# A change to a kernel

A Trainium2 kernel in Tile for eight cores. Each change is traced through the code before it is run; then its result is given, and at the end why.

## The inputs

From the reference program:

~~~python
kernel_name = 'mk_macaron_d1_jaxref_r8_5bdc24'
~~~

The reference program's inputs, by name, type and shape, before any split over the cores:

~~~text
L0_attn_x: bfloat16 [1, 2048, 256]
L0_attn_Wq: bfloat16 [256, 256]
L0_attn_Wk: bfloat16 [256, 256]
L0_attn_Wv: bfloat16 [256, 256]
L0_attn_Wo: bfloat16 [256, 256]
L0_ffn_gate_w: bfloat16 [64, 256]
L0_ffn_w_gate: bfloat16 [64, 96, 256]
L0_ffn_w_up: bfloat16 [64, 96, 256]
L0_ffn_w_down: bfloat16 [64, 256, 96]
~~~

## The kernel

This version passes the check below. Parts that the changes do not touch are left out, as marked.

~~~python
# ... lines 1 to 4 stand in the diff
F32 = mybir.dt.float32
BF16 = mybir.dt.bfloat16
AF = mybir.ActivationFunctionType
ALU = mybir.AluOpType
GROUPS = [list(range(8))]
# ... lines 10 to 16 stand in the diff
    e = ("core_a", "core_b", "hbm")
    return {
        "L0_ffn_w_gate": (e, None, None),
        "L0_ffn_w_up": (e, None, None),
        "L0_ffn_w_down": (e, None, None),
    }
def kernel(tc, ins, outs):
    nc = tc.nc
    PSUM = bass.MemoryType.PSUM
    x = ins["L0_attn_x"]
    out = outs[0]
    pid_sp = nc.sync.partition_id()
    pid_act = nc.scalar.partition_id()
    ident_np = np.eye(128, dtype=np.float32)
    sel_np = np.zeros((128, 4, 128), np.float32)
    for p in range(128):
        for c in range(4):
            sel_np[32 * c + p // 16, c, p] = 0.25
    low_np = np.zeros((128, 128), np.float32)
    for k in range(128):
        for m in range(128):
            if k % 32 < 8 and m % 32 == k % 32 and k // 32 < m // 32:
                low_np[k, m] = 1.0
# ... lines 40 to 47 stand in the diff
    sum_np = np.zeros((128, 4, OWN), np.float32)
    for p in range(128):
        for b in range(4):
            sum_np[p, b, 4 * (p % 16) + b] = 1.0
    seltri_d = nc.inline_tensor(np.concatenate([sel_np.reshape(128, 512), tri_np, sum_np.reshape(128, 256)], axis=1), name="seltri_const")
    from contextlib import ExitStack
    with ExitStack() as es:
# ... lines 55 to 60 stand in the diff
        for h in range(2):
            (nc.sync, nc.scalar)[h].dma_start(
                out=xpair[64 * h:64 * h + 64],
                in_=x[0].rearrange("(q h r i) d -> h i r q d", q=2, h=2, r=8)[h][:, bass.ds((pid_sp, pid_act)[h], 1), :, :].rearrange("i r q d -> i (r q) d"),
            )
        ident = cst.tile([128, 128], F32, name="ident")
        nc.gpsimd.dma_start(out=ident[:], in_=ident_d[:, :])
        gwn = cst.tile([E, D], BF16, name="gwn")
        nc.scalar.dma_start(out=gwn[:], in_=ins["L0_ffn_gate_w"][:, :])
        wgn = cst.tile([128, 6, D], BF16, name="wgn")
        nc.sync.dma_start(out=wgn[:], in_=ins["L0_ffn_w_gate"].rearrange("e f d -> (e f) d").rearrange("(p j) d -> p j d", j=6))
        wun = cst.tile([128, 6, D], BF16, name="wun")
        nc.scalar.dma_start(out=wun[:], in_=ins["L0_ffn_w_up"].rearrange("e f d -> (e f) d").rearrange("(p j) d -> p j d", j=6))
        low = cst.tile([128, 128], F32, name="low")
        nc.sync.dma_start(out=low[:], in_=low_d[:, :])
        seltri = cst.tile([128, 896], BF16, name="seltri")
        nc.gpsimd.dma_start(out=seltri[:], in_=seltri_d[:, :])
        sel = seltri[:, 0:512].rearrange("p (c m) -> p c m", c=4)
        tri = seltri[:, 512:640]
        summ = seltri[:, 640:896].rearrange("p (b m) -> p b m", b=4)
        wdn = cst.tile([128, 2, 8, F], BF16, name="wdn")
# ... lines 82 to 94 stand in the diff
            ))
            for t, nm in enumerate(["Wq", "Wk", "Wv", "Wo"]):
                ds.append(nc.sync.dma_start(out=wan[:, t], in_=ins["L0_attn_" + nm].rearrange("(k p) d -> p k d", p=128)))
            for d in ds:
                tc.add_manual_dep(d.ins, after.ins.name, mybir.DependencyInfo(mybir.DependencyClass.Sync, mybir.DependencyReason.DATA), reason="loads behind the first exchange")
        identb = cst.tile([128, 128], BF16, name="identb")
        nc.vector.tensor_copy(identb[:], ident[:])
        mhalf = cst.tile([128, 2], F32, name="mhalf")
        nc.vector.memset(mhalf[:], -0.5)
        ones = cst.tile([128, CH], BF16, name="ones")
        nc.vector.memset(ones[:], 1.0)
        gwT = cst.tile([128, 2, E], F32, name="gwT")
# ... lines 107 to 118 stand in the diff
            nc.vector.memset(qkvT[c][0:64, 2], 0.0)
        cr = [cst.tile([OWN, 8, 32], BF16, name=f"cr{c}") for c in range(NCH)]
        fr = [cst.tile([OWN, 8, D], BF16, name=f"fr{c}") for c in range(NCH)]
# ... lines 122 to 130 stand in the diff
            nc.vector.memset(V[c][:, :, :, 16:17], 1.0)
        x1 = cst.tile([OWN, NCH, D], F32, name="x1")
        x2 = cst.tile([OWN, NCH, D], F32, name="x2")
        cp = [0]
        def evac(o, i):
            cp[0] += 1
            if cp[0] % 2:
                nc.vector.tensor_copy(o, i)
            else:
                nc.scalar.copy(o, i)
        def prep_gate():
            p = mmtile([128, 2, E], BF16, "pgw")
            for k in range(2):
                nc.tensor.transpose(p[:, k, :], gwn[:, k * 128:(k + 1) * 128], identb[:E, :E])
            nc.vector.tensor_copy(gwT[:], p[:])
        def prep_gu(which):
            for j0 in range(0, 6, 2):
                for src, dst in (((wgn, wgT), (wun, wuT))[which],):
                    p = mmtile([128, 2, 2, 128], BF16, "pw")
                    for j in range(2):
                        for k in range(2):
                            nc.tensor.transpose(p[:, j, k, :], src[:, j0 + j, k * 128:(k + 1) * 128], identb[:])
                    nc.scalar.copy(dst[:, j0:j0 + 2], p[:])
        def prep_down():
            for j0 in range(0, 6, 2):
                p = mmtile([128, 2, D], BF16, "pd")
                for j in range(2):
                    for k in range(2):
                        v = wdn[:, k].rearrange("d e (a j) -> d e a j", j=6)[:, :, :, j0 + j]
                        nc.tensor.transpose(p[:, j, k * 128:(k + 1) * 128], v, identb[:])
                nc.vector.tensor_copy(wdT[:, j0:j0 + 2], p[:])
        def prep_attn():
            for t in range(4):
                for k in range(2):
                    p = mmtile([128, D], BF16, "pa")
                    for kk in range(2):
                        nc.tensor.transpose(p[:, kk * 128:(kk + 1) * 128], wan[:, t, kk, k * 128:(k + 1) * 128], identb[:])
                    yield
                    put = nc.scalar.copy if k else nc.vector.tensor_copy
# ... lines 170 to 182 stand in the diff
        cc = fast.enter_context(tc.collective(replica_groups=GROUPS, shared_outs=shared, sems=4 + 1 + 4 + 4 + 8 + 4 + 4 + 4 + 1, stream="all"))
        free = list(cc.sems)
        slow = []
        def send(*legs):
            if slow:
                with tc.collective(replica_groups=GROUPS, shared_outs=[leg[0] for leg in legs], sems=1, stream="slow") as one:
                    (s0,) = one.sems
                    tot = sum(one.remote_dma_broadcast_einops(dst, src, remote_sem=s0, **{kind: pat}) for dst, src, kind, pat in legs)
                    one.wait_inc(s0, tot, acquire=[leg[0] for leg in legs])
                return None
            s0 = free.pop()
            tot = 0
            for dst, src, kind, pat in legs:
                tot += cc.remote_dma_broadcast_einops(dst, src, remote_sem=s0, **{kind: pat})
            return s0, tot
# ... lines 198 to 201 left out
        sx, sw, sy, sq, sc_, sf = {}, {}, {}, {}, {}, {}
# ... lines 203 to 209 left out
        def layernorm(src, dst):
            st = wk.tile([OWN, 6], F32, name="bnst")
            nc.vector.bn_stats(st[:], src)
            mv = wk.tile([OWN, 2], F32, name="bnmv")
            nc.vector.bn_aggr(mv[:], st[:])
            rs = yield from rstd(mv[:, 1:2], OWN, 1)
            yield
            nc.vector.tensor_scalar(out=dst, in0=src, scalar1=mv[:, 0:1], scalar2=rs[:OWN, 0:1], op0=ALU.subtract, op1=ALU.mult)
        def finish(g):
            while True:
                try:
                    next(g)
                except StopIteration as e:
                    return e.value
        def topk(pl, n, q):
# ... lines 225 to 238 left out
            for a in range(q):
                nc.scalar.activation(ex[:n, a], lg[:n, a], AF.Exp, bias=nm[:n, a:a + 1], accum_out=sm[:n, a:a + 1])
# ... lines 241 to 244 left out
            nc.vector.tensor_tensor(mk[:n, :q], lg[:n, :q], rp[:n, :q], op=ALU.is_gt)
            yield
            nc.vector.reciprocal(rc[:n, :q], sm[:n, :q])
            for a in range(q):
                nc.vector.tensor_scalar(out=pr[:n, a], in0=ex[:n, a], scalar1=rc[:n, a:a + 1], scalar2=1e-30, op0=ALU.mult, op1=ALU.max)
            nc.vector.tensor_tensor(wt[:n, :q], pr[:n, :q], mk[:n, :q], op=ALU.mult)
            return wt
        wkp1 = cst.tile([128, CH], BF16, name="wkp1")
        xs1 = cst.tile([128, NCH, 2, OWN], BF16, name="xs1")
        def route1_a():
            st = wk.tile([128, 2, 6], F32, name="bnst2")
            mv = wk.tile([128, 2, 2], F32, name="bnmv2")
            for q in range(2):
                nc.vector.bn_stats(st[:, q], xpair[:, q])
            for q in range(2):
                nc.vector.bn_aggr(mv[:, q], st[:, q])
            rs = finish(rstd(mv[:, :, 1], 128, 2))
            for q in range(2):
                xn = wk.tile([128, D], F32, name="xn")
                nc.vector.tensor_scalar(out=xn[:], in0=xpair[:, q], scalar1=mv[:, q, 0:1], scalar2=rs[:, q:q + 1], op0=ALU.subtract, op1=ALU.mult)
                p = mmtile([128, 2, 128], F32, "pxt")
                for k in range(2):
                    nc.tensor.transpose(p[:, k, :], xn[:, k * 128:(k + 1) * 128], ident[:])
                (nc.scalar.copy, nc.vector.tensor_copy)[q](xs1[:, 2 * q:2 * q + 2], p[:].rearrange("p k (c i) -> p c k i", c=2))
                for c in (2 * q, 2 * q + 1):
                    sx[1, c] = send((xT[1, c][:], xs1[:, c].rearrange("p k i -> p (k i)"), "repeat", "R p f -> S p R f"))
                xf = wk.tile([128, 2, 128], F32, name="xf1")
                last = (nc.vector.tensor_copy, nc.scalar.copy)[q](xf[:], p[:])
# ... lines 273 to 275 left out
        def route1_b(xfs, meanwhile):
            pl = mmtile([128, 2, E], F32, "plg")
# ... lines 278 to 283 left out
            pw = mmtile([E, 2, 128], BF16, "pwt")
            for q in range(2):
                nc.tensor.transpose(pw[:, q], wt[:, q], identb[:])
            ws = cst.tile([E, NCH, OWN], BF16, name="ws1")
            nc.vector.tensor_copy(ws[:].rearrange("e (q h) i -> e q (h i)", q=2), pw[:])
            sw[1] = send(*[(wr1[32 * c:32 * c + 8], ws[:, c], "rearrange", "R (S e) i -> S e R i") for c in range(NCH)])
        def gate1():
            recv(sw[1], wr1[:])
            wrf = wr1[:].rearrange("e r i -> e (r i)")
            ind = wk.tile([128, CH], BF16, name="ind")
            nc.vector.tensor_single_scalar(ind[:], wrf, 0.0, op=ALU.is_gt)
            cs = wk.tile([128, CH], F32, name="th", bufs=2)
            nc.vector.tensor_tensor_scan(cs[:], ones[:], ind[:], initial=0.0, op0=ALU.mult, op1=ALU.add)
            pt = mmtile([128, 1], F32, "ptot")
            nc.tensor.matmul(pt[:], lhsT=low[:], rhs=cs[:, CH - 1:CH], start=True, stop=True)
            co = wk.tile([128, 1], F32, name="capoff")
            nc.vector.tensor_scalar(out=co[:], in0=pt[:], scalar1=-1.0, scalar2=float(CAP), op0=ALU.mult, op1=ALU.add)
            nc.vector.scalar_tensor_tensor(out=wkp1[:], in0=cs[:], scalar=co[:], in1=wrf, op0=ALU.is_le, op1=ALU.mult)
        def route3(c):
            xn = wk.tile([OWN, D], F32, name="xn3")
            yield from layernorm(x2[:, c, :], xn[:])
            yield
            p = mmtile([128, 2, OWN], F32, "pxt")
# ... lines 307 to 310 left out
            nc.scalar.copy(xs[:], p[:].rearrange("p a b -> p (a b)"))
            yield
            sx[3, c] = send((xT[3, c][:], xs[:], "repeat", "R p f -> S p R f"))
# ... lines 314 to 317 left out
            pl = mmtile([OWN, 1, E], F32, "plg")
            for k in range(2):
                nc.tensor.matmul(pl[:, 0], lhsT=xf[:, k, :], rhs=gwT[:, k, :], start=(k == 0), stop=(k == 1))
            yield
            wt = yield from topk(pl, OWN, 1)
            yield
            pw = mmtile([E, OWN], BF16, "pwt")
            nc.tensor.transpose(pw[:], wt[:OWN, 0], identb[:OWN, :OWN])
            yield
# ... lines 327 to 358 stand in the diff
                yield
            def tile(j):
                if j == 0:
                    recv(sx[st, c], xT[st, c][:])
                pg = mmtile([128, CH], F32, "pg")
                pu = mmtile([128, CH], F32, "pu")
                for dst, w in ((pg, wgT), (pu, wuT)):
                    for k in range(2):
                        nc.tensor.matmul(dst[:], lhsT=w[:, j, k, :], rhs=xT[st, c][:, :, k * OWN:(k + 1) * OWN], start=(k == 0), stop=(k == 1))
                yield
                a = wk.tile([128, CH], BF16, name="ha", bufs=7)
                if silu:
                    nc.scalar.activation(a[:], pg[:], AF.Silu)
                else:
                    th = wk.tile([128, CH], F32, name="th", bufs=2)
                    nc.scalar.activation(th[:], pg[:], AF.Tanh, scale=0.5)
                if j < late:
                    u = wk.tile([128, CH], BF16, name="hu", bufs=6)
                    nc.scalar.copy(u[:], pu[:])
                else:
                    u = pu
                yield
                b = None
                if j >= late:
                    b = wk.tile([128, CH], BF16, name="hb", bufs=4)
                    nc.vector.tensor_tensor(b[:], u[:], state["sc"][:], op=ALU.mult)
                    yield
                if not silu:
                    nc.vector.scalar_tensor_tensor(out=a[:], in0=th[:], scalar=1.0, in1=pg[:], op0=ALU.add, op1=ALU.mult)
                    if j < late:
                        yield
                if b is None:
# ... lines 391 to 397 stand in the diff
                for q in range(2):
                    yp = mmtile([128, 2, D], F32, "yp")
                    for j in range(6):
                        hv = hs[j][:].rearrange("p (s a b) -> p b s a", s=8, b=4)
                        for b in range(2):
                            nc.tensor.matmul(yp[:, b, :], lhsT=hv[:, 2 * q + b], rhs=wdT[:, j, :],
                                             start=(j == 0 and b == 0), stop=(j == 5), skip_group_check=True)
                    yield
                    nc.scalar.copy(ysend[:, 2 * q:2 * q + 2], yp[:])
                    yield
                sy[st, c] = send((yr[st, c][:], ysend[:], "rearrange", "R (S a) b d -> S (R a) b d"))
                yield
            g, sn, d = ("G", "S", "D") if st == 1 else ("g", "s", "d")
# ... lines 411 to 414 left out
        def reduce_y(st, c, last):
            recv(sy[st, c], yr[st, c][:])
            p = mmtile([OWN, D], F32, "pry")
            for b in range(4):
                nc.tensor.matmul(p[:], lhsT=summ[:, b, :], rhs=yr[st, c][:, b, :], start=(b == 0), stop=(b == 3 and not last))
            return p
        def post1(c):
            xn = wk.tile([OWN, D], BF16, name="xn2")
            src = x1[:, c, :]
            if not slow:
                p = reduce_y(1, c, True)
                nc.tensor.matmul(p[:], lhsT=identb[:OWN, :OWN], rhs=xown[:, c, :], start=False, stop=True)
                yield
                src = p[:]
                nc.scalar.copy(x1[:, c, :], p[:])
            yield from layernorm(src, xn[:])
            yield
            p = mmtile([128, 2, OWN], BF16, "pxt2")
            for k in range(2):
                nc.tensor.transpose(p[:, k, :], xn[:, k * 128:(k + 1) * 128], identb[:OWN, :OWN])
            yield
# ... lines 436 to 489 stand in the diff
            pvt = mmtile([128, 4, 64], BF16, "pvt")
            vf = qkvT[c][0:64, 2].rearrange("p r i -> p (r i)")
            for b in range(4):
                nc.tensor.transpose(pvt[:, b, :], vf[:, b * 128:(b + 1) * 128], identb[:64, :64])
            yield
            nc.vector.tensor_copy(V[c][:, :, :, 0:16], pvt[:].rearrange("p b (j a) -> p b j a", j=2)[:, :, :, 0:16])
            yield
        def attn(c):
# ... lines 498 to 500 left out
            def weights():
                for u in range(2 * (c + 1)):
                    cur = []
                    for n in range(2):
# ... lines 505 to 508 left out
                        for j in range(2):
                            g = 2 * n + j
                            sp = mmtile([128, CH], F32, "sp")
                            nc.tensor.matmul(sp[:, lo:], lhsT=kf[32 * g:32 * g + 16, kb * 128:(kb + 1) * 128], rhs=qf[32 * g:32 * g + 16, lo:], start=True, stop=True)
                            sps.append(sp)
                        cur.append((kc, kb, lo, sps))
                    yield
                    units[u] = []
                    for kc, kb, lo, sps in cur:
                        pts = []
                        for j in range(2):
                            pT = wk.tile([128, CH], BF16, name="pT", bufs=9)
                            nc.scalar.activation(pT[:, lo:], sps[j][:, lo:], AF.Exp, scale=0.25)
                            pts.append(pT)
                        yield
                        if kc == c:
                            for pT in pts:
                                nc.vector.tensor_tensor(pT[:, lo:lo + 128], pT[:, lo:lo + 128], tri, op=ALU.mult)
                                if kb == 1:
                                    nc.vector.memset(pT[:, 0:lo], 0.0)
                        units[u].append((kc, kb, lo, pts))
# ... lines 530 to 536 stand in the diff
                        for j in range(2):
                            pv4 = pts[j][:].rearrange("p (s a b) -> p b s a", s=8, b=4)
                            for b in range(4):
                                nc.tensor.matmul(o[16 * r0:, b, j, :], lhsT=pv4[:, b, r0:, :], rhs=V[kc][:, kb, j, :],
                                                 start=(u == 0 and i == 0 and j == 0 and b == 0), stop=(u == 2 * c + 1 and i == 1), skip_group_check=True)
                    yield
                den = o[:, :, :, 16].rearrange("p b j -> p (b j)")
                clip = wk.tile([128, 8], F32, name="clip")
                nc.vector.tensor_scalar(out=clip[:], in0=den, scalar1=DEN_LO, scalar2=DEN_HI, op0=ALU.max, op1=ALU.min)
                nc.vector.tensor_tensor(okay[:, c, 0:8], clip[:], den, op=ALU.is_equal)
                yield
                yield from attn_out(c, o, clip)
            return weights(), values()
        def attn_out(c, o, den):
            rc = wk.tile([128, 4, 2, 1], F32, name="rcp")
            nc.vector.reciprocal(rc[:].rearrange("p b j a -> p (b j a)"), den[:])
            cs = cst.tile([128, 4, 32], BF16, name=f"cs_{c}")
            nc.vector.tensor_tensor(cs[:].rearrange("p b (j a) -> p (b j) a", j=2), o[:].rearrange("p b j a -> p (b j) a")[:, :, 0:16],
                                    rc[:].rearrange("p b j a -> p (b j) a").to_broadcast([128, 8, 16]), op=ALU.mult)
            yield
            sc_[c] = send((cr[c][:], cs[:], "rearrange", "R (S a) b d -> S (a b) R d"))
            yield
        def verdict():
            p = mmtile([16, 40], F32, "pok")
            nc.tensor.matmul(p[:], lhsT=ones[:, 0:16], rhs=okay[:].rearrange("p c n -> p (c n)"), start=True, stop=True)
            yield
            mine = cst.tile([16, 4], BF16, name="mine")
            nc.vector.tensor_reduce(out=mine[:], in_=p[:].rearrange("p (a b) -> p a b", a=4), op=ALU.min, axis=mybir.AxisListType.X)
            yield
            verdict_sem.append(send((flags[:], mine[:], "repeat", "R p f -> S p R f")))
            yield
        def judge():
            recv(verdict_sem[0], flags[:])
            low_ = cst.tile([1, 1], F32, name="lowest")
            nc.vector.tensor_reduce(out=low_[:], in_=flags[0:1].rearrange("p r f -> p (r f)"), op=ALU.min, axis=mybir.AxisListType.X)
            bad = cst.tile([1, 1], mybir.dt.int32, name="bad")
            nc.vector.tensor_single_scalar(bad[:], low_[:], 127.5, op=ALU.is_lt)
# ... lines 574 to 580 stand in the diff
                    def scores(kc):
                        sp = mmtile([128, CH], F32, "sp")
                        nc.tensor.matmul(sp[:], lhsT=q, rhs=qkvT[kc][32 * j:32 * j + 16, 1].rearrange("p r i -> p (r i)"), start=True, stop=True)
                        if kc < c:
                            return sp
                        t = wk.tile([128, CH], F32, name="th")
                        nc.vector.tensor_copy(t[:], sp[:])
                        nc.gpsimd.affine_select(out=t[:], in_=t[:], pattern=[[-1, CH]], compare_op=ALU.is_ge, fill=-3.0e38, base=b, channel_multiplier=4)
                        return t
                    mx = wk.tile([128, NCH], F32, name="smx")
                    for kc in range(c + 1):
                        nc.vector.tensor_reduce(out=mx[:, kc:kc + 1], in_=scores(kc)[:], op=ALU.max, axis=mybir.AxisListType.X)
                    nm = wk.tile([128, 1], F32, name="snm")
                    nc.vector.tensor_reduce(out=nm[:], in_=mx[:, :c + 1], op=ALU.max, axis=mybir.AxisListType.X)
                    nc.vector.tensor_scalar_mul(nm[:], nm[:], -0.25)
                    for kc in range(c + 1):
                        pe = wk.tile([128, CH], BF16, name="pT", bufs=9)
                        nc.scalar.activation(pe[:], scores(kc)[:], AF.Exp, scale=0.25, bias=nm[:])
                        pp = mmtile([128, 4, 128], BF16, "spp")
                        for kb in range(4):
                            nc.tensor.transpose(pp[:, kb], pe[:, kb * 128:(kb + 1) * 128], identb[:])
                        pt = wk.tile([128, CH], BF16, name="pT", bufs=9)
                        nc.vector.tensor_copy(pt[:], pp[:].rearrange("p k q -> p (k q)"))
                        for kb in range(4):
                            nc.tensor.matmul(o[:, b, j, :], lhsT=pt[:, kb * 128:(kb + 1) * 128], rhs=V[kc][:, kb, j, :],
                                             start=(b == 0 and j == 0 and kc == 0 and kb == 0), stop=(kc == c and kb == 3), skip_group_check=True)
# ... lines 607 to 609 left out
        def post2(c):
            recv(sc_[c], cr[c][:])
            p = mmtile([128, 2, OWN], BF16, "pct")
            cf = cr[c][:].rearrange("p r d -> p (r d)")
            for k in range(2):
                nc.tensor.transpose(p[:, k, :], cf[:, k * 128:(k + 1) * 128], identb[:OWN, :OWN])
# ... lines 616 to 619 left out
            po = mmtile([OWN, D], F32, "po")
            for k in range(2):
                nc.tensor.matmul(po[:], lhsT=ct[:, k, :], rhs=woT[:, k, :], start=(k == 0), stop=(k == 1))
            yield
            nc.vector.tensor_tensor(x2[:, c, :], po[:], x1[:, c, :], op=ALU.add)
            yield from route3(c)
        def fin(c):
            p = reduce_y(3, c, False)
            yield
            fo = cst.tile([OWN, D], BF16, name=f"fo{c}")
            nc.vector.tensor_tensor(fo[:], p[:], x2[:, c, :], op=ALU.add)
            yield
            sf[c] = send((fr[c][:], fo[:], "repeat", "R p f -> S p R f"))
            recv(sf[c], fr[c][:])
            nc.sync.dma_start(out=out[0, c * CH:(c + 1) * CH, :].rearrange("(r i) d -> i r d", r=8), in_=fr[c][:])
# ... lines 635 to 642 stand in the diff
        with tc.manual_schedule(engines={ET.PE}):
            ra = route1_a()
            xfs = [next(ra)]
            xfs.append(next(ra))
            next(ra, None)
            prep_gate()
            prep_gu(0)
            rb = route1_b(xfs, lambda: prep_gu(1))
            next(rb)
            def early(*js):
                for j in js:
                    for _ in range(3):
                        next(stages[f"G0{j}"])
            early(0, 1)
            next(rb, None)
            prep_down()
            early(2, 3, 4)
            gate1()
# ... lines 661 to 685 stand in the diff
        fast.close()
        with tc.If(redo != 0):
            slow.append(True)
            for c in range(NCH):
                finish(post1(c))
            for c in range(NCH):
                attn_true_max(c)
                finish(post2(c))
            for c in range(NCH):
                for g in sorted((g for g in moe(3, c, False).items()), key=lambda kv: "sgd".index(kv[0][0])):
                    finish(g[1])
                finish(fin(c))
~~~

## The check

Each version is built for the chip and then run in the instruction-level simulator with its race detector on. The run must end, and the outputs must be finite and agree with the reference within bounds. A version can fail by a data race, a semaphore race, a deadlock, NaN or inf, wrong values, a read of memory that it has not written, or a refusal by the build. The simulator fills memory that was never written with NaN and refuses most reads of bytes that still belong to an earlier tile. Tile gives a tile its slot at its first write; tiles of one tag take their slots in the order in which the code first writes them, while other ready work may be reordered; a deadlock over slots is found when the kernel is built. The race detector takes semaphore waits and drains, with what follows from them, as order. Queue order serves between TensorE's matmuls and transposes, except in the row-tile case below; on another engine it does not order a compute instruction's write after an earlier compute instruction's read, whatever the distance. It also counts as data races, when nothing orders them, two engines on one PSUM bank and 32-partition quadrant, reads included; two matmuls from different row tiles of one tiling mode into one bank and quadrant; and two Pool instructions in which different Q7 cores both read or both write the same 16 partitions, the cores being counted from each operand's start partition. A wait on an engine's compute instruction covers its earlier compute instructions. Most reads of SBUF or PSUM bytes last written under another tensor's name are refused, padding included.

## Change 1, to the kernel above

~~~diff
--- before.py
+++ after.py
@@ -1,4 +1,5 @@
 import math
+import ml_dtypes
 import numpy as np
 import concourse.bass as bass
 from concourse import mybir
@@ -10,7 +11,7 @@
 S, D, E, F, H, DK = 2048, 256, 64, 96, 16, 16
 NCH, CH, OWN = 4, 512, 64
 CAP = 2 * S * 8 // E
-QMAX, KMAX = 560.0, 140.0
+NMAX = 16.0
 DEN_LO, DEN_HI = 1e-30, 1e34
 EPS = 1e-5
 def input_shard_spec():
@@ -40,8 +41,21 @@
     tri_np = np.triu(np.ones((128, 128), np.float32))
     inv = np.exp(-math.log(10000.0) * np.arange(0, DK, 2, dtype=np.float32) / DK).astype(np.float32)
     fr_np = np.arange(S, dtype=np.float32)[:, None] * inv[None, :]
-    rope_np = np.concatenate([np.cos(fr_np), -np.sin(fr_np), np.sin(fr_np)], axis=1).astype(np.float32)
-    rope_np = np.ascontiguousarray(rope_np.reshape(NCH, 8, OWN, 24))
+    ang = fr_np.reshape(NCH, 8, OWN, 8).transpose(1, 3, 0, 2)
+    rope_np = np.zeros((8, 8, 2, 8, NCH, 2, OWN), np.float32)
+    for o in range(2):
+        rope_np[:, :, o, :, :, 0] = np.cos(ang)[:, None]
+        rope_np[:, :, o, :, :, 1] = (np.sin(ang) if o else -np.sin(ang))[:, None]
+    rope_np = np.ascontiguousarray(rope_np.reshape(8, 128, NCH * 2 * OWN))
+    late_np = np.zeros((128, 768), np.float32)
+    for p in range(128):
+        late_np[p, 0:128] = np.arange(128) // 16 == p // 16
+        if p < 64:
+            m = np.arange(64)
+            late_np[p, 128:192] = (m % 8 == p % 8) & (p // 8 < m // 8)
+            late_np[p, 192:256] = m % 8 == p % 8
+            late_np[p, 256 + 128 * (p // 8 % 4):384 + 128 * (p // 8 % 4)] = 0.25 * (np.arange(128) // 16 == p % 8)
+    late_d = nc.inline_tensor(late_np.astype(ml_dtypes.bfloat16), name="late_const")
     ident_d = nc.inline_tensor(ident_np, name="ident_const")
     low_d = nc.inline_tensor(low_np, name="low_const")
     rope_d = nc.inline_tensor(rope_np, name="rope_const")
@@ -55,6 +69,14 @@
         cst = es.enter_context(tc.sbuf_pool(name="cst", bufs=1))
         wk = es.enter_context(tc.sbuf_pool(name="wk", bufs=2))
         ps = es.enter_context(tc.tile_pool(name="ps", bufs=1, space=PSUM))
+        acc = ps.tile([128, CH], F32, name="acc", tag="acc", bufs=1)
+        idle = acc[:, 256:512]
+        sums = acc[:, 0:136].rearrange("p (b j a) -> p b j a", b=4, j=2)
+        zero = cst.tile([128, 128], BF16, name="zero")
+        nc.gpsimd.memset(zero[:], 0.0)
+        nc.vector.memset(idle, 0.0)
+        def spin():
+            nc.tensor.matmul(idle, lhsT=zero[:], rhs=wgT[:, 0].rearrange("p k m -> p (k m)"), start=False, stop=True, skip_group_check=True)
         def mmtile(shape, dtype=F32, name="mm"):
             return ps.tile(shape, dtype, name=name, tag="mm", bufs=7)
         xpair = cst.tile([128, 2, D], BF16, name="xpair")
@@ -82,13 +104,18 @@
         for k in range(2):
             nc.sync.dma_start(out=wdn[:, k], in_=ins["L0_ffn_w_down"].rearrange("e (k d) f -> k d e f", k=2)[k])
         wan = cst.tile([128, 4, 2, D], BF16, name="wan")
-        rope = cst.tile([OWN, NCH, 24], F32, name="rope")
+        rope = cst.tile([128, NCH, 2, OWN], F32, name="rope")
+        late_c = cst.tile([128, 768], BF16, name="late_c")
+        hsum = late_c[:, 0:128]
+        below, same = late_c[:OWN, 128:192], late_c[:OWN, 192:256]
+        sel3 = late_c[:OWN, 256:768].rearrange("p (r m) -> p r m", r=4)
         xown = cst.tile([OWN, NCH, D], BF16, name="xown")
         def late_loads(after):
             ds = [nc.sync.dma_start(
-                out=rope[:],
-                in_=rope_d[:, :, :, :].rearrange("c r i k -> i r c k")[:, bass.ds(pid_sp, 1), :, :].rearrange("i r c k -> i (r c) k"),
+                out=rope[:].rearrange("p c v i -> p (c v i)"),
+                in_=rope_d[bass.ds(pid_sp, 1), :, :].rearrange("r p f -> p (r f)"),
             )]
+            ds.append(nc.sync.dma_start(out=late_c[:], in_=late_d[:, :]))
             ds.append(nc.sync.dma_start(
                 out=xown[:],
                 in_=x[0].rearrange("(c r i) d -> i r c d", c=NCH, r=8)[:, bass.ds(pid_sp, 1), :, :].rearrange("i r c d -> i (r c) d"),
@@ -107,12 +134,13 @@
         wgT = cst.tile([128, 6, 2, 128], BF16, name="wgT")
         wuT = cst.tile([128, 6, 2, 128], BF16, name="wuT")
         wdT = cst.tile([128, 6, D], BF16, name="wdT")
-        wqkvT = cst.tile([128, 2, 3, D], BF16, name="wqkvT")
+        wqkT = cst.tile([128, 2, 2, 2, 2, 128], BF16, name="wqkT")
+        wvT = cst.tile([128, 2, D], BF16, name="wvT")
         woT = cst.tile([128, 2, D], BF16, name="woT")
         xT = {(st, c): cst.tile([128, 8, 2 * OWN], BF16, name=f"xT{st}_{c}") for st in (1, 3) for c in range(NCH)}
         wr1 = cst.tile([128, 8, OWN], BF16, name="wr1")
         nc.vector.memset(wr1[:], 0.0)
-        wr3 = [cst.tile([8, 8, OWN], BF16, name=f"wr3_{c}") for c in range(NCH)]
+        wr3 = [cst.tile([64, OWN], BF16, name=f"wr3_{c}") for c in range(NCH)]
         yr = {(st, c): cst.tile([128, 4, D], BF16, name=f"yr{st}_{c}") for st in (1, 3) for c in range(NCH)}
         qkvT = [cst.tile([128, 3, 8, OWN], BF16, name=f"qkvT{c}") for c in range(NCH)]
         for c in range(NCH):
@@ -122,9 +150,9 @@
         flags = cst.tile([16, 8, 4], BF16, name="flags")
         okay = cst.tile([128, NCH, 10], BF16, name="okay")
         nc.vector.memset(okay[:], 1.0)
-        limit = cst.tile([OWN, 2], F32, name="limit")
-        nc.vector.memset(limit[:, 0:1], QMAX)
-        nc.vector.memset(limit[:, 1:2], KMAX)
+        minus = cst.tile([128, 1], F32, name="minus")
+        nc.vector.memset(minus[:], -1.0)
+        tots = cst.tile([64, NCH], BF16, name="tots")
         shared = [t[:] for t in [flags, *xT.values(), wr1, *wr3, *yr.values(), *qkvT, *cr, *fr]]
         V = [cst.tile([128, 4, 2, 17], BF16, name=f"V{c}") for c in range(NCH)]
         for c in range(NCH):
@@ -170,13 +198,15 @@
                     if t == 3:
                         put(woT[:, k], p[:])
                     else:
-                        o = wqkvT[:, k, t, :].rearrange("p (j s a) -> p j s a", j=2, s=8)
                         for j in range(2):
                             if t < 2:
-                                put(o[:, j].rearrange("p s (o m) -> p s o m", o=2),
-                                    p[:].rearrange("p (s j m o) -> p j s o m", s=8, j=2, o=2)[:, j])
+                                put(wqkT[:, k, t, j, 0].rearrange("p (s o m) -> p o s m", s=8, o=2), p[:].rearrange("p (s j m o) -> p j o s m", s=8, j=2, o=2)[:, j])
                             else:
-                                put(o[:, j], p[:].rearrange("p (s j a) -> p j s a", s=8, j=2)[:, j])
+                                put(wvT[:, k, 128 * j:128 * j + 128].rearrange("p (s a) -> p s a", s=8), p[:].rearrange("p (s j a) -> p j s a", s=8, j=2)[:, j])
+                        if t < 2:
+                            for o in range(2):
+                                a, b = (wqkT[:, k, t, :, v].rearrange("p j (s o m) -> p j s o m", s=8, o=2) for v in range(2))
+                                nc.gpsimd.tensor_copy(b[:, :, :, o], a[:, :, :, 1 - o])
                     yield
         fast = ExitStack()
         es.enter_context(fast)
@@ -327,32 +357,40 @@
             ws = cst.tile([E, OWN], BF16, name=f"ws3_{c}")
             nc.vector.tensor_copy(ws[:], pw[:])
             yield
-            sw[3, c] = send((wr3[c][:], ws[:], "rearrange", "R (S e) i -> S e R i"))
-            yield
-        cum = {}
+            sw[3, c] = send((wr3[c][:], ws[:], "rearrange", "R (S e) i -> S (R e) i"))
+            yield
         def gate3(c):
             recv(sw[3, c], wr3[c][:])
-            wrf = wr3[c][:].rearrange("e r i -> e (r i)")
-            ind = wk.tile([8, CH], BF16, name="ind3")
-            nc.vector.tensor_single_scalar(ind[:], wrf, 0.0, op=ALU.is_gt)
-            cs = wk.tile([8, CH], F32, name="cs3")
-            nc.vector.tensor_tensor_scan(cs[:], ones[:8], ind[:], initial=(0.0 if c == 0 else cum[c - 1][:, CH - 1:CH]), op0=ALU.mult, op1=ALU.add)
-            cum[c] = cs
-            wkp = wk.tile([8, CH], BF16, name="wkp3")
-            nc.vector.scalar_tensor_tensor(out=wkp[:], in0=cs[:], scalar=float(CAP), in1=wrf, op0=ALU.is_le, op1=ALU.mult)
+            ind = wk.tile([64, OWN], BF16, name="ind3")
+            nc.vector.tensor_single_scalar(ind[:], wr3[c][:], 0.0, op=ALU.is_gt)
+            cs = wk.tile([64, OWN], F32, name="cs3")
+            nc.vector.tensor_tensor_scan(cs[:], ones[:64, :OWN], ind[:], initial=0.0, op0=ALU.mult, op1=ALU.add)
+            nc.vector.tensor_copy(tots[:, c:c + 1], cs[:, OWN - 1:OWN])
+            yield
+            po = mmtile([64, 1], F32, "poff")
+            for n in range(c + 1):
+                nc.tensor.matmul(po[:], lhsT=below if n == c else same, rhs=tots[:, n:n + 1], start=(n == 0), stop=(n == c))
+            yield
+            thr = wk.tile([64, 1], F32, name="thr")
+            nc.vector.tensor_scalar(out=thr[:], in0=po[:], scalar1=-1.0, scalar2=float(CAP), op0=ALU.mult, op1=ALU.add)
+            wkp = wk.tile([64, OWN], BF16, name="wkp3")
+            nc.vector.scalar_tensor_tensor(out=wkp[:], in0=cs[:], scalar=thr[:, 0:1], in1=wr3[c][:], op0=ALU.is_le, op1=ALU.mult)
             return wkp
-        def moe(st, c, silu, late=0):
+        def moe(st, c, silu, late=0, on_dve=(1, 3, 5)):
             hs = {}
             state = {}
             def scores():
                 if st == 3:
-                    state["wkp"] = gate3(c)
+                    state["wkp"] = yield from gate3(c)
                     yield
                 psc = mmtile([128, CH], F32, "psc")
                 if st == 1:
                     nc.tensor.matmul(psc[:], lhsT=sel[:, c], rhs=wkp1[:], start=True, stop=True)
                 else:
-                    nc.tensor.matmul(psc[:], lhsT=sel[:8, 0], rhs=state["wkp"][:], start=True, stop=True)
+                    for r in range(4):
+                        for h in range(2):
+                            rows = slice(32 * h, 32 * h + 32)
+                            nc.tensor.matmul(psc[:, (4 * h + r) * OWN:(4 * h + r + 1) * OWN], lhsT=sel3[rows, r], rhs=state["wkp"][rows], start=True, stop=True)
                 yield
                 state["sc"] = wk.tile([128, CH], BF16, name="sc", bufs=4)
                 nc.scalar.activation(state["sc"][:], psc[:], AF.Copy, scale=2.0 if silu else 1.0)
@@ -391,7 +429,7 @@
                     b = wk.tile([128, CH], BF16, name="hb", bufs=4)
                     nc.vector.tensor_tensor(b[:], u[:], state["sc"][:], op=ALU.mult)
                 hs[j] = wk.tile([128, CH], BF16, name="h", bufs=9)
-                (nc.vector if j in ((1, 3, 5) if late else (3, 5)) else nc.gpsimd).tensor_tensor(hs[j][:], a[:], b[:], op=ALU.mult)
+                (nc.vector if j in on_dve else nc.gpsimd).tensor_tensor(hs[j][:], a[:], b[:], op=ALU.mult)
                 yield
             def down():
                 ysend = cst.tile([128, 4, D], BF16, name=f"ysend{c}")
@@ -436,54 +474,46 @@
             xt = wk.tile([128, 2, OWN], BF16, name="xt2")
             nc.vector.tensor_copy(xt[:], p[:])
             yield
-            pqk = mmtile([OWN, 2 * D], F32, "pqk")
-            pv = mmtile([OWN, D], F32, "pv")
-            for k in range(2):
-                nc.tensor.matmul(pqk[:], lhsT=xt[:, k, :], rhs=wqkvT[:, k, 0:2, :], start=(k == 0), stop=(k == 1))
-            for k in range(2):
-                nc.tensor.matmul(pv[:], lhsT=xt[:, k, :], rhs=wqkvT[:, k, 2, :], start=(k == 0), stop=(k == 1))
-            yield
-            gate = identb[:OWN, :OWN]
+            pq = mmtile([128, 2, 4, OWN], F32, "pq")
+            pv = mmtile([128, 6, OWN], F32, "pv")
+            for v in range(2):
+                for t in range(2):
+                    for j in range(2):
+                        for k in range(2):
+                            nc.tensor.matmul(pq[:, v, 2 * j + t], lhsT=wqkT[:, k, t, j, v], rhs=xt[:, k, :], start=(k == 0), stop=(k == 1))
+            for j in range(2):
+                for k in range(2):
+                    nc.tensor.matmul(pv[:, j], lhsT=wvT[:, k, 128 * j:128 * j + 128], rhs=xt[:, k, :], start=(k == 0), stop=(k == 1))
+            yield
+            qs = cst.tile([128, 2, 3, OWN], BF16, name=f"qs{c}")
             if not slow:
-                sqr = wk.tile([OWN, 2 * D], BF16, name="sqr", bufs=1)
-                nc.scalar.activation(sqr[:], pqk[:], AF.Square)
-            yield
-            qb = wk.tile([OWN, 3 * D], BF16, name="qb")
-            t1 = wk.tile([OWN, 64, 8], F32, name="t1", bufs=1)
-            nc.vector.tensor_tensor(t1[:], pqk[:].rearrange("p (n m) -> p n m", m=8), rope[:, c, 0:8].unsqueeze(1).to_broadcast([OWN, 64, 8]), op=ALU.mult)
-            t2 = wk.tile([OWN, 32, 2, 8], F32, name="t2", bufs=1)
-            qv = pqk[:].rearrange("p (n o m) -> p n o m", o=2, m=8)
-            for o in range(2):
-                nc.vector.tensor_tensor(t2[:, :, o, :], qv[:, :, 1 - o, :], rope[:, c, 8 + 8 * o:16 + 8 * o].unsqueeze(1).to_broadcast([OWN, 32, 8]), op=ALU.mult)
+                sqr = wk.tile([128, 4, OWN], BF16, name="sqr", bufs=1)
+                nc.scalar.activation(sqr[:], pq[:, 0], AF.Square, scale=1.0 / NMAX)
+            yield
+            t1 = wk.tile([128, 4, OWN], F32, name="t1", bufs=1)
+            t2 = wk.tile([128, 4, OWN], F32, name="t2", bufs=1)
+            for v, t_ in ((0, t1), (1, t2)):
+                nc.vector.tensor_tensor(t_[:], pq[:, v], rope[:, c, v].unsqueeze(1).to_broadcast([128, 4, OWN]), op=ALU.mult)
             yield
             if not slow:
-                part = sqr[:].rearrange("p (h a) -> p h a", a=DK)
-                for w in (8, 4, 2, 1):
-                    half = wk.tile([OWN, 2 * H, w], F32, name=f"nrm{w}", bufs=1)
-                    nc.gpsimd.tensor_tensor(half[:], part[:, :, 0:w], part[:, :, w:2 * w], op=ALU.add)
-                    part = half
-            yield
-            nc.scalar.copy(qb[:, 2 * D:], pv[:])
-            yield
-            nc.vector.tensor_tensor(qb[:, :2 * D], t1[:].rearrange("p n m -> p (n m)"), t2[:].rearrange("p n o m -> p (n o m)"), op=ALU.add)
-            yield
+                nc.tensor.matmul(pv[:, 2:6], lhsT=hsum, rhs=sqr[:], start=True, stop=True)
+            yield
+            nc.scalar.copy(qs[:, :, 2], pv[:, 0:2])
             if not slow:
-                top = wk.tile([OWN, 2], F32, name="ntop")
-                nc.vector.tensor_reduce(out=top[:], in_=part[:].rearrange("p (t h) a -> p t (h a)", t=2), op=ALU.max, axis=mybir.AxisListType.X)
-                fit = wk.tile([OWN, 2], F32, name="fit")
-                nc.vector.tensor_tensor(fit[:], top[:], limit[:], op=ALU.is_le)
-                gt = wk.tile([OWN, OWN], BF16, name="gate")
-                nc.vector.tensor_scalar(out=gt[:], in0=identb[:OWN, :OWN], scalar1=fit[:, 0:1], scalar2=fit[:, 1:2], op0=ALU.mult, op1=ALU.mult)
-                nc.vector.tensor_copy(okay[:OWN, c, 8:10], fit[:])
-                gate = gt[:]
-            yield
-            pt = mmtile([128, 6, OWN], F32, "pqt")
-            for t in range(6):
-                nc.tensor.matmul(pt[:, t, :], lhsT=qb[:, t * 128:(t + 1) * 128], rhs=gate if t < 4 else identb[:OWN, :OWN], start=True, stop=True)
-            yield
-            qs = cst.tile([128, 2, 3, OWN], BF16, name=f"qs{c}")
-            nc.vector.tensor_copy(qs[:].rearrange("p j t i -> p t j i"), pt[:].rearrange("p (t j) i -> p t j i", j=2))
-            yield
+                over = wk.tile([128, 4, OWN], BF16, name="over", bufs=1)
+                exc = wk.tile([128, 1], F32, name="exc")
+                nc.scalar.activation(over[:], pv[:, 2:6], AF.Relu, bias=minus[:], accum_out=exc[:])
+            yield
+            qd = qs[:, :, 0:2].rearrange("p j t i -> p j (t i)")
+            a, b, n = (t_.rearrange("p (j t) i -> p j (t i)", j=2) for t_ in (t1[:], t2[:], pv[:, 2:6]))
+            if slow:
+                nc.vector.tensor_tensor(qd, a, b, op=ALU.add)
+            else:
+                nc.vector.tensor_tensor(t1[:], t1[:], t2[:], op=ALU.add)
+                nc.vector.scalar_tensor_tensor(out=qd, in0=n, scalar=1.0, in1=a, op0=ALU.is_le, op1=ALU.mult)
+            yield
+            if not slow:
+                nc.gpsimd.tensor_single_scalar(okay[:, c, 8:9], exc[:], 0.0, op=ALU.is_le)
             sq[c] = send(*[(qkvT[c][32 * g:32 * g + 16], qs[:, g % 2], "rearrange", "R (S a) t i -> S a t R i") for g in range(4)])
             yield
             recv(sq[c], qkvT[c][:])
@@ -530,7 +560,7 @@
                         if kc == c:
                             yield
             def values():
-                o = ps.tile([128, 4, 2, 17], F32, name="ops", tag="acc", bufs=1)
+                o = sums
                 for u in range(2 * (c + 1)):
                     for i, (kc, kb, lo, pts) in enumerate(units[u]):
                         r0 = 0 if lo == 128 else lo // 64
@@ -574,7 +604,7 @@
             return nc.values_load(bad[:], min_val=0, max_val=1)
         verdict_sem = []
         def attn_true_max(c):
-            o = ps.tile([128, 4, 2, 17], F32, name="ops", tag="acc", bufs=1)
+            o = sums
             for b in range(4):
                 for j in range(2):
                     q = qkvT[c][32 * j:32 * j + 16, 0].rearrange("p r i -> p (r i)").rearrange("p (n b) -> p b n", b=4)[:, b, :]
@@ -635,8 +665,8 @@
             yield
         stages = {"W0": prep_attn(), "X0": verdict()}
         for c in range(NCH):
-            stages.update(moe(1, c, c == 1, 6 if c == 0 else 0))
-            stages.update(moe(3, c, c == 3, 6 if c == 3 else 2))
+            stages.update(moe(1, c, (False, True, False, False)[c], (6, 0, 0, 0)[c], ((1, 3, 5), (3, 5), (3, 5), (3, 5))[c]))
+            stages.update(moe(3, c, (False, False, False, True)[c], (2, 2, 2, 6)[c], ((1, 3, 5), (1, 3, 5), (1, 3, 5), (1, 3, 5))[c]))
             stages[f"P{c}"], stages[f"Q{c}"], stages[f"F{c}"] = post1(c), post2(c), fin(c)
             stages[f"A{c}"], stages[f"B{c}"] = attn(c)
         ET = mybir.EngineType
@@ -661,25 +691,27 @@
             early(5)
         with tc.manual_schedule(engines={ET.PE, ET.Activation, ET.DVE, ET.Pool}):
             order = (
-                "G10 S2 G10 S0 S2 G11 S0 G00 W0 G01 G11 G12 W0 G02 W0 G12 G13 G03 W0 G04 G05 W0 G13 S1 S1 W0 W0 S3 W0 G10 W0 S3 "
-                "D0 G11 G10 G12 G13 G11 G14 D0 W0 G13 W0 G14 G14 G15 W0 W0 G15 G15 G20 W0 W0 G20 G20 G21 W0 D0 G12 G14 G15 G20 "
-                "G21 G21 G21 G22 D0 D1 G22 G22 D0 G22 G23 D1 P0 G23 G23 G24 P0 D1 G23 G24 P0 P0 G24 P0 G25 D1 P0 G24 P0 G25 G25 "
-                "G25 G30 P0 D1 P0 P0 P0 D2 G30 G30 P1 D2 P0 G31 P1 D2 P0 G31 P1 G30 P1 P0 G31 D2 P1 P1 G32 P0 D2 G31 P1 G32 G32 "
-                "G32 G33 P1 P1 P2 G33 P1 P1 G33 G34 P2 P1 G34 G35 P0 P2 P1 G33 G35 P1 P1 P0 G34 P1 P0 G34 G35 A0 P2 G35 A0 P1 P2 "
-                "P1 D3 A0 A0 P2 A0 A0 D3 A0 P2 A0 A0 A0 B0 P2 A1 P2 P2 P2 A1 B0 D3 A1 B0 P2 P2 A1 B0 D3 A1 P2 B0 D3 B1 P2 A1 A1 "
-                "P2 A1 Q0 Q0 P3 Q0 A1 A1 P2 Q0 B1 P3 Q0 A1 A1 A1 P3 A1 A1 A1 B1 Q0 B1 P3 Q0 P2 A2 B1 Q0 B1 Q0 A2 Q0 B1 P3 Q0 P3 "
-                "A2 A2 Q0 A2 Q1 P3 Q1 A2 Q1 Q0 Q0 B2 Q1 P3 A2 Q0 A2 Q1 B2 Q1 Q0 A2 Q0 P3 P3 Q1 g00 Q1 Q0 P3 Q1 Q1 P3 A2 P3 g00 "
-                "s0 A2 Q1 P3 A2 B2 g01 Q1 P3 Q1 A2 Q1 g01 P3 g00 A2 B2 Q1 s0 A2 A2 Q1 P3 Q1 A2 A2 Q1 s0 A2 P3 B2 g00 A2 A2 A2 "
-                "g02 s1 A3 g02 A3 B2 g01 A3 B2 s1 g01 g03 B2 s1 g02 B2 B3 g03 A3 g03 A3 g02 Q2 g03 A3 g04 Q2 A3 g04 g04 A3 Q2 "
-                "g04 B3 A3 Q2 g05 A3 Q2 g05 g05 A3 B3 Q2 g05 Q2 A3 g10 A3 Q2 Q2 Q2 g10 Q2 A3 B3 Q2 d0 A3 g10 g10 A3 Q2 Q2 A3 Q2 "
-                "B3 Q2 A3 Q2 A3 Q2 A3 B3 s2 g11 d0 d0 g11 A3 A3 g11 A3 A3 g11 d0 A3 s2 d0 B3 A3 A3 A3 s2 g12 B3 g12 g12 g13 B3 "
-                "g12 B3 F0 g13 g13 g14 F0 B3 g13 F0 X0 g14 g15 g14 Q3 X0 g15 Q3 g20 X0 g14 g15 Q3 g20 Q3 g21 g22 g15 g21 Q3 Q3 "
-                "d1 g20 g22 g21 g20 Q3 d1 g21 d1 Q3 g22 Q3 Q3 g22 Q3 d1 g23 Q3 Q3 Q3 g24 g23 d1 g23 Q3 g24 g25 g23 Q3 F1 Q3 g25 "
-                "g24 Q3 g30 g25 g24 g30 g31 s3 g31 g32 g32 g33 g25 s3 F1 g33 g34 F1 s3 d2 g34 g30 g31 g32 g35 d2 d2 g33 g34 g35 "
-                "g35 d2 d3 d2 d3 d3 F2 d3 F2 d3 F2 F3 F3 F3 "
+                "W0 S0 W0 W0 S0 W0 W0 W0 W0 W0 W0 W0 W0 W0 W0 W0 W0 W0 S1 G01 S1 G10 G05 S2 G03 G10 G11 G02 G10 G12 G04 G11 G11 S2 G00 "
+                "G13 G12 G12 G13 G13 G14 G13 G10 D0 G14 G14 G11 G15 D0 D0 G12 G15 G15 G14 G15 G20 D0 D0 D1 G20 G20 P0 D1 G20 G21 P0 D1 "
+                "G21 G21 P0 G21 P0 G22 D1 P0 D1 G22 G22 G23 P0 G22 P0 G23 G23 G23 P1 P0 P0 P0 P1 G24 P0 P0 P1 S3 G24 G25 P1 S3 P0 P1 "
+                "G24 G25 G30 P1 G24 P1 G25 G30 G30 P0 G25 P1 G31 P1 P1 P0 P1 D2 G30 G31 P1 G31 G32 D2 P1 G31 A0 G32 G32 A0 G32 D2 A0 A0 "
+                "A0 P1 A0 D2 P1 G33 A0 D2 A0 A0 A0 B0 G33 G33 P2 G33 A1 P2 A1 B0 G34 P2 A1 B0 P2 G35 G34 G34 P2 B0 P2 G35 P2 G34 G35 P2 "
+                "G35 B1 A1 B0 P2 D3 A1 A1 P2 Q0 Q0 D3 D3 P2 P2 Q0 D3 A1 Q0 P2 D3 A1 B1 Q0 A1 A1 P2 Q0 P2 P3 A1 Q0 P3 A1 Q0 Q0 Q0 A1 P3 "
+                "B1 Q0 A1 A1 A1 Q0 A2 P3 Q0 A2 Q0 B1 P3 Q0 g00 A2 P3 B1 B1 A2 B1 g00 Q0 Q0 B2 A2 Q0 g00 P3 A2 Q1 Q1 A2 P3 P3 Q1 A2 Q1 "
+                "P3 B2 A2 g01 Q1 P3 s0 Q1 P3 Q1 Q1 B2 Q1 Q1 P3 A2 g01 Q1 A2 g01 Q1 A2 s0 P3 s0 A2 P3 Q1 Q1 A2 B2 Q1 s0 Q1 A2 A2 Q1 g02 "
+                "Q1 A2 s0 g00 A2 g01 g02 A2 B2 s1 g02 A2 A2 s1 g03 A2 s1 A3 g02 g03 A3 B2 g03 B2 A3 s1 B2 g04 B2 g03 s1 B3 A3 g04 g04 "
+                "A3 Q2 g04 Q2 Q2 A3 Q2 g05 A3 Q2 g05 g05 A3 B3 Q2 g10 A3 g05 Q2 g11 g10 Q2 B3 g10 g11 Q2 g12 Q2 g10 g11 A3 g12 g12 A3 "
+                "Q2 g11 d0 A3 g12 Q2 A3 d0 A3 B3 g13 A3 g14 g13 g13 Q2 Q2 A3 g14 g14 A3 B3 Q2 d0 A3 g14 g13 A3 d0 A3 Q2 B3 Q2 Q2 d0 g15 "
+                "A3 A3 A3 A3 g15 s2 A3 B3 g15 s2 A3 A3 A3 g20 s2 g15 s2 s2 B3 g20 g21 B3 B3 B3 d1 g20 g21 g20 g21 Q3 Q3 d1 g22 g21 Q3 "
+                "g22 g22 g23 Q3 d1 g23 Q3 g23 Q3 Q3 g23 d1 g24 Q3 Q3 Q3 d1 g22 Q3 g24 Q3 g25 g30 Q3 Q3 g25 Q3 g30 Q3 g25 Q3 g31 Q3 g24 "
+                "g25 g32 g31 s3 s3 g24 g32 g33 s3 s3 g33 g34 s3 g35 g34 g32 g30 g31 g35 d2 d2 d2 g33 g34 g35 d3 d2 d2 d3 d3 d3 d3 F2 X0 "
+                "F2 F1 X0 F2 X0 F1 F0 F1 F0 F3 F0 F3 F3 "
             )
             for name in order.split():
-                next(stages[name])
+                if name == "Z":
+                    spin()
+                else:
+                    next(stages[name])
             for name, g in stages.items():
                 assert next(g, None) is None, name
         redo = judge()
~~~

### Trace

1. Hunks in the diff's order.
 - Imports and constants: `ml_dtypes` is added, and `NMAX` replaces `QMAX, KMAX`.
 - Constants: `rope_np` becomes [8, 128, 1024]; `late_np` [128, 768] is new, as bf16.
 - Pools: one `acc` tile [128, 512] F32 on tag `acc`, with views `idle` (256:512) and `sums` (0:136); `zero`; `spin`.
 - Loads: `rope` is [128, 4, 2, 64]; `late_c` gives `hsum`, `below`, `same`, `sel3`.
 - Tiles: `wqkT`, `wvT`; `wr3` is [64, 64]; `minus`, `tots`.
 - `prep_attn`: new layout, with Pool copies for the swapped halves.
 - `gate3`: 64-partition scan, with offsets by matmul into `poff`.
 - `scores`: eight matmuls into `psc` for stage 3.
 - `tile`: `on_dve`.
 - `post1`: transposed QKV, norms on PE.
 - `values` and `attn_true_max`: `o = sums`.
 - `stages` and `order` are rewritten.

2. `rope`. `ang = fr_np.reshape(NCH, 8, OWN, 8).transpose(1, 3, 0, 2)` has axes r, m, c, i. `rope_np[:, :, o, :, :, 0]` has shape (8, 8, 8, 4, 64), and `[:, None]` broadcasts over s. Row p = 16s + 8o + m carries cos, then -sin for o = 0 and +sin for o = 1. The load picks one r by `bass.ds(pid_sp, 1)` and moves [128, 512] floats: 4·2·64 = 512. The stated reshape `(8, 128, NCH * 2 * OWN)` is also 512 wide, and 8·2·8 = 128 rows. Consistent.

3. `late_c`. Columns: 128 + 64 + 64 + 4·128 = 768. It is written by the DMA appended to `ds`, under the same name, before its views are read. For p < 64, p = 8R + e: `below` joins equal e with a later R, and `sel3` block r = R % 4 holds 0.25 on the 16 rows of expert e. All values are exact in bf16.

4. `acc`. Does `sums` read anything unwritten? `nc.vector.memset(idle, 0.0)` writes only columns 256:512. Columns 0:136 get their first write from the value matmuls, whose first one has `start=(u == 0 and ...)`; with c = 0 and u = 0 the shapes are as before. `spin` would use `idle` with start=False, but the new `order` contains no "Z", so it is never issued. One tile keeps the `acc` slot, so no second tile waits for it.

5. `prep_attn`. For t < 2, `put` writes v = 0 in (s o m) order: out [128, o, s, m] against `p` as [128, o, s, m], 2·8·8 = 128. Then `nc.gpsimd.tensor_copy(b[:, :, :, o], a[:, :, :, 1 - o])` fills v = 1 from SBUF to SBUF, both j at once, after both j were put. Pool never touches PSUM, and each core reads and writes its own 16 partitions. Every element of v = 1 is written for o = 0 and o = 1. Nothing is missing.

6. `post1`. `pq` holds 2·4·64 = 512 floats, exactly one bank; `pv` holds 384. Each of the eight `pq` groups has start at k = 0 and finishes at k = 1 before the next begins, so clearing the bank's bits hurts no open group, because cleared bits leave data alone. All have K = 128, one row tile. Later `pv[:, 2:6]` is written with start=True after groups 0:2 are finished; their data stay. `hsum` sums 16 rows of squares scaled by 1/256, so `n <= 1` means a norm of at most 16. `qd` is [128, 2, 128], while `a` and `n` have (j t) order 2j + t, as `pq` does. In the vector op one input is PSUM (`n`) and one SBUF (`a`); legal. `pq[:, v]` with `rope` is likewise one PSUM input. `okay[:, c, 8:9]` is Pool from SBUF `exc`; column 9 keeps 1.0. The Relu with accumulator reads `minus`, set by memset. This closes.

7. `gate3`. The send pattern `"R (S e) i -> S (R e) i"` fills all 64 rows, so no memset is needed. Counts per row reach at most 64, exact in bf16 `tots`. For c = 2, `po` sums `same` over n = 0, 1 and `below` for n = 2: earlier chunks of all ranks, then lower ranks of this chunk. `thr` = CAP - offset. K = 64 throughout, one row tile, and one open group. In `order`, s0 comes five times: the old three plus the two new yields of `gate3`. That agrees.

8. `scores`, stage 3. For c = 0 the loop runs:
 - r = 0, h = 0: `lhsT=sel3[0:32, 0]`, `rhs=wkp[0:32]`, output `psc[:, 0:64]`.
 - r = 0, h = 1: `sel3[32:64, 0]`, `wkp[32:64]`, output `psc[:, 256:320]`.
 - r = 1, h = 0: rows 0:32, output 64:128. The middle trip, r = 2, h = 1, uses rows 32:64 with output 384:448; the last, r = 3, h = 1, gives 448:512.
 
 The values are right: block 4h + r is rank R's columns. Are the starts safe? Each matmul is its own finished group on its own columns, so clearing bits loses nothing.

9. Is the order between h = 0 and h = 1 given? Both contract over K = 32, the first from partition 0, the second from partition 32. The Trainium skill's TensorE page ties the row of the tile position to the operands' start partition at 0/32/64/96, so these are row tiles 0 and 32 of the same 32-row mode, and tiles in distinct row groups run concurrently. Both write 128 output partitions, all four quadrants, of the one `psc` tile: 512 floats, 2 KiB, one bank. Disjoint columns do not help, since the conflict is by bank and quadrant. The PSUM page states that two TensorE writes from different row tiles of one tiling mode into one bank and quadrant raise the collision.

10. Does anything printed insert a wait between them? The eight calls are consecutive with no `yield`, no reader on another engine and no semaphore. Both are on PE, where queue order does not serve across row tiles. Queue order is all that two PE writes of one PSUM tile receive; keeping row tiles in separate banks is left to the kernel. The contrast in the attention code is visible: `kf[32 * g:32 * g + 16]` for different g goes to a fresh `sp` per j, hence to separate banks. The former `sel[:8, 0]` was a single row tile. So the pair r = 0, h = 0/1 is unordered in every schedule, and the opposite pair h = 1 to the next r's h = 0 as well.

11. Remaining places. `on_dve` only moves the final product between DVE and Pool, all SBUF operands. The new `order` re-times the tags `mm`, `th`, `ha`; the omitted lines hide some yield counts, so the slot cycle cannot be formed fully. The printed s0 count fits, and nothing printed shows a cycle. SBUF growth is a few KiB at most, with `wr3`, `t1` and `t2` shrinking.

12. Weighing. The only fault found is the `psc` pair in `scores`, certain on the first s0 score step of every run, and again for every chunk. Values would otherwise be correct. A build-time slot deadlock from the rewritten `order` remains a lesser possibility. The forecast is that the race detector reports two matmuls from different row tiles in one PSUM bank and quadrant.

Verdict before the run: it fails with a data race (chance of passing: 6 in 100).

### Result

The version failed with a data race.

~~~text
concourse.bass_interp.WorkerRaceCondition: Worker process crashed during simulation: 1 (exit code 1), 2 (exit code 1), 3 (exit code 1), 4 (exit code 1), 7 (exit code 1), 8 (exit code 1)
Worker 1 raised bass_rust.PsumBankConflict: PSUM bank conflict (core 0): PE WRITE(psc_1652) and the earlier PE WRITE(psc_1652) both use PSUM bank 1, partitions 0-31, and nothing orders them: the earlier instruction is PE instruction #1191 and engine PE is only synchronized with PE instructions through #1141. PSUM collision: two Tensor Engine matmuls from different row tiles (stationary operands at SBUF partitions 0 and 32, tiling mode 32x128) write the same PSUM bank quadrant (partitions 0-127 and 0-127) without ordering. The PE array runs different row tiles of one tiling mode concurrently; o [cut]
Prior Instruction I-1653 :  PE Matmult wait:S[DVE_88]>=202 out=[dt.float32@psc_1652_set:[[512, 128], [1, 64]]] in=[dt.bfloat16@wkp3_1614_set:[[64, 32], [1, 64]], dt.bfloat16@late_c_131_set+256:[[768, 32], [1, 128]]] start_tensor_calc=True stop_tensor_calc=True tile_size=(32, 128) tile_position=(0, 0) ldweights=False  layer=timed_kernel
Current Instruction I-1654 :  PE Matmult out=[dt.float32@psc_1652_set+256:[[512, 128], [1, 64]]] in=[dt.bfloat16@wkp3_1614_set+2048:[[64, 32], [1, 64]], dt.bfloat16@late_c_131_set+24832:[[768, 32], [1, 128]]] start_tensor_calc=True stop_tensor_calc=True tile_size=(32, 128) tile_position=(32, 0) ldweights=False  layer=timed_kernel
Prior Instruction Traceback:
File "kernel.py", line 714, in kernel
next(stages[name])
File "kernel.py", line 393, in scores
nc.tensor.matmul(psc[:, (4 * h + r) * OWN:(4 * h + r + 1) * OWN], lhsT=sel3[rows, r], rhs=state["wkp"][rows], start=True, stop=True)
~~~

## Trying a fix

Steps 8 to 10 found it. Prior I-1653 has tile_position=(0, 0) and writes psc_1652 at column 0; current I-1654 has (32, 0) and writes at +256, both 32x128. A repair can contract all 64 rows from partition 0, with one zero-padded `sel3` block per rank.

~~~diff
--- before.py
+++ after.py
@@ -48,5 +48,5 @@
         rope_np[:, :, o, :, :, 1] = (np.sin(ang) if o else -np.sin(ang))[:, None]
     rope_np = np.ascontiguousarray(rope_np.reshape(8, 128, NCH * 2 * OWN))
-    late_np = np.zeros((128, 768), np.float32)
+    late_np = np.zeros((128, 1280), np.float32)
     for p in range(128):
         late_np[p, 0:128] = np.arange(128) // 16 == p // 16
@@ -55,5 +55,5 @@
             late_np[p, 128:192] = (m % 8 == p % 8) & (p // 8 < m // 8)
             late_np[p, 192:256] = m % 8 == p % 8
-            late_np[p, 256 + 128 * (p // 8 % 4):384 + 128 * (p // 8 % 4)] = 0.25 * (np.arange(128) // 16 == p % 8)
+            late_np[p, 256 + 128 * (p // 8):384 + 128 * (p // 8)] = 0.25 * (np.arange(128) // 16 == p % 8)
     late_d = nc.inline_tensor(late_np.astype(ml_dtypes.bfloat16), name="late_const")
     ident_d = nc.inline_tensor(ident_np, name="ident_const")
@@ -106,8 +106,8 @@
         wan = cst.tile([128, 4, 2, D], BF16, name="wan")
         rope = cst.tile([128, NCH, 2, OWN], F32, name="rope")
-        late_c = cst.tile([128, 768], BF16, name="late_c")
+        late_c = cst.tile([128, 1280], BF16, name="late_c")
         hsum = late_c[:, 0:128]
         below, same = late_c[:OWN, 128:192], late_c[:OWN, 192:256]
-        sel3 = late_c[:OWN, 256:768].rearrange("p (r m) -> p r m", r=4)
+        sel3 = late_c[:OWN, 256:1280].rearrange("p (r m) -> p r m", r=8)
         xown = cst.tile([OWN, NCH, D], BF16, name="xown")
         def late_loads(after):
@@ -388,8 +388,6 @@
                     nc.tensor.matmul(psc[:], lhsT=sel[:, c], rhs=wkp1[:], start=True, stop=True)
                 else:
-                    for r in range(4):
-                        for h in range(2):
-                            rows = slice(32 * h, 32 * h + 32)
-                            nc.tensor.matmul(psc[:, (4 * h + r) * OWN:(4 * h + r + 1) * OWN], lhsT=sel3[rows, r], rhs=state["wkp"][rows], start=True, stop=True)
+                    for r in range(8):
+                        nc.tensor.matmul(psc[:, r * OWN:(r + 1) * OWN], lhsT=sel3[:, r], rhs=state["wkp"][:], start=True, stop=True)
                 yield
                 state["sc"] = wk.tile([128, CH], BF16, name="sc", bufs=4)
~~~

All eight matmuls now contract K = 64 from partition 0, one row tile, so queue order serves. Block r is nonzero only on rows 8r to 8r + 7, so the values stay. The table ends at 256 + 8·128 = 1280 columns, 1 KiB more per partition, which the shrunken `wr3`, `cs3` and `wkp3` should cover. No slot or yield changes. The main risk is a second fault, hidden so far, later in the rewritten schedule. Chance of passing: 85 in 100.

The patched version gave wrong values.

~~~text
AssertionError: relative error 2.106240e-02 > 2e-2
assert 0.021062403762691077 < 0.02
~~~

### A second try, on top of the first

The row-tile conflict is gone; a value fault it hid now shows: relative error 2.106240e-02 against 2e-2. In `weights`, an off-diagonal entry joins `units[u]` only after the yield behind its exponentials, so unit 0 is full at the fourth A step, unit 2 at the tenth. `values` silently takes what is listed. The rewritten `order` issues the first B1 after three A1, the third B2 after nine A2, the first B3 after three A3 and the third B3 after nine A3. Each drops one key block. The old `order` already dropped one at the first B3, likely within the bound. A repair can list off-diagonal entries once their exponentials are issued, while diagonal ones wait for their mask. This mends all four places and leaves the schedule alone.

~~~diff
--- before.py
+++ after.py
@@ -549,4 +549,6 @@
                             nc.scalar.activation(pT[:, lo:], sps[j][:, lo:], AF.Exp, scale=0.25)
                             pts.append(pT)
+                        if kc != c:
+                            units[u].append((kc, kb, lo, pts))
                         yield
                         if kc == c:
@@ -555,5 +557,5 @@
                                 if kb == 1:
                                     nc.vector.memset(pT[:, 0:lo], 0.0)
-                        units[u].append((kc, kb, lo, pts))
+                            units[u].append((kc, kb, lo, pts))
                         if kc == c:
                             yield
~~~

Off-diagonal units are now full at steps 3, 6 and 9, and every B step in `order` finds both entries; diagonal units still fill after masking. The restored matmuls hold their `pT` slots longer, but recounted they leave at most four pairs live, eight tiles of nine, so no slot cycle is expected. The remaining risk is that the small excess in error has another source, such as the new `NMAX` sending the run down the slow branch. Chance of passing: 77 in 100.

The patched version passed the check.

The pass bears out both causes: only the listing hunk separates it from the wrong-value run, and `NMAX` stayed at 16.0. The two patches together cure both faults: the first puts all `psc` matmuls on one row tile, and the second issues the dropped value matmuls, each of which waits for its exponentials like the others. The restored blocks hold their `pT` slots longer. Neither patch was run on a chip. The count of A steps rests on left-out lines 505 to 508, which set `kc`, `kb` and `lo`: it takes the earlier chunks' units to come first and no `yield` to stand there. By that count the old `order` dropped one block at the first B3, and the second try called its error only likely within the bound; the kernel before the change passed the check, so its error was within it. The closing `assert` still would not notice a short `units[u]`; a length check in `values` is the place to mend.

## Why change 1 failed

For the PSUM conflict the PSUM and TensorE pages of the Trainium skill decide: row tiles of one tiling mode run concurrently, so they may not write one bank and quadrant unordered, whatever their columns. Before the change the single operand `sel[:8, 0]` kept this to one row tile. A chip would be harmed: the PSUM page measured error 1004 for such writes at four or more fp32 columns, and these have 64. This kernel on a chip: not run.

The second fault has its rule in the generators. `enumerate(units[u])` walks whatever the Python list holds when the kernel is built, and tile dependencies order only instructions that were issued; a matmul never issued leaves no trace for a detector. Its keys then vanish from the numerator and from `den` alike, so the output stays finite and is slightly wrong. Before the change, the old `order` ran enough A steps before the first B1, the third B2 and the third B3, and was short only at the first B3.

The trace in hindsight. Steps 9 and 10 decided the first failure.

False: step 1, "`rope_np` becomes [8, 128, 1024]"; the last size is `NCH * 2 * OWN` = 4·2·64 = 512, as step 2 itself has it. False too: step 12, "Values would otherwise be correct". The rewritten `order` dropped key blocks, and the first patched version gave wrong values. Step 11 looked in `order` only for a slot cycle; the A and B tokens also had to be counted against the yields of `weights`.

The slot cycle that step 11 could not form is settled by the result: the build finished and simulation began, and the patched version keeps the same `order`.

To carry over. When a matmul's contraction is split into partition slices such as 0:32 and 32:64, check that the slices' outputs go to different PSUM banks or quadrants, or that a wait orders them; disjoint columns of one bank are not enough. When a schedule of generators is rewritten, count that each producer has filled its list before the consumer walks it: a missing entry raises nothing.
